# A change to a kernel

A Trainium2 kernel in raw Bass. Each change is traced through the code before it is run; then its result is given, and at the end why.

## The inputs

The reference program's inputs, by name, type and shape:

~~~text
L0_attn_x: float32 [8, 512, 128]
L0_attn_norm_w: float32 [128]
L0_attn_x_proj_w: float32 [136, 128]
L0_attn_dt_proj_w: float32 [128, 8]
L0_attn_dt_proj_b: float32 [128]
L0_attn_A_log: float32 [128, 64]
L0_attn_D: float32 [128]
L0_attn_out_proj_w: float32 [128, 128]
L0_ffn_w_gate: float32 [8, 128]
L0_ffn_W1: float32 [8, 128, 512]
L0_ffn_b1: float32 [8, 512]
L0_ffn_W2: float32 [8, 512, 128]
L0_ffn_b2: float32 [8, 128]
~~~

## The kernel

This version passes the check below. Parts that the changes do not touch are left out, as marked.

~~~python
# ... lines 1 to 3 stand in the diff
ALU = mybir.AluOpType
ACT = mybir.ActivationFunctionType
AXIS_X = mybir.AxisListType.X
F32 = mybir.dt.float32
BF16 = mybir.dt.bfloat16
P = 128
DIM = 128
STATE = 64
CHUNK = 64
TOK = 512
TILES = TOK // P
CHUNKS = TOK // CHUNK
DT_RANK = 8
EXPERTS = 8
HID = 512
KT = HID // P
C_GROUP = 32
C_GROUPS = STATE // C_GROUP
PARTS = 3
GROUP = 8
GROUPS = STATE // GROUP
QUARTER = 16
QUARTERS = STATE // QUARTER
BLOCK = 16
BLOCKS = TOK // BLOCK
PAIRS = P // BLOCK
PLANES = 4
GELU_RING = 4
# ... lines 32 to 38 stand in the diff
    eng.wait_ge(sem, count)
def sandwich_kernel(nc, x, norm_w, x_proj_wT, dt_proj_wT, dt_proj_b, A_log, D, out_proj_wT,
                    w_gateT, W1, b1, W2, b2, ident_in, earlier_in, out):
    B = x.shape[0]
    x_dram = x.rearrange("b (j p) d -> b p j d", p=P)
    out_dram = out.rearrange("b (j p) d -> b p j d", p=P)
    b_planes = [nc.dram_tensor(f"b_planes{i}", [PLANES, QUARTERS, BLOCK, BLOCKS * QUARTER], BF16, kind="Internal").ap()
                for i in range(2)]
    with ExitStack() as ctx:
        def sb(name, shape, dt=F32):
            return ctx.enter_context(nc.sbuf_tensor(name, shape, dt))
# ... lines 50 to 55 left out
        select = sb("select", [PARTS * C_GROUP, C_GROUP], BF16)
        earlier = sb("earlier", [P, EXPERTS, EXPERTS])
        minus_half = sb("minus_half", [P, TILES])
# ... lines 59 to 63 left out
        a_exp = sb("a_exp", [P, STATE])
        a_neg = sb("a_neg", [P, STATE])
        d_skip = sb("d_skip", [P, 1])
        w_out = sb("w_out", [P, DIM])
        w_gate = sb("w_gate", [P, EXPERTS])
        w_up = sb("w_up", [P, EXPERTS, HID])
        b_up = sb("b_up", [P, EXPERTS, KT])
# ... lines 71 to 87 stand in the diff
        rms = sb("rms", [P, TILES])
        rstd_rms = sb("rstd_rms", [P, TILES])
# ... lines 90 to 96 stand in the diff
        gate_e = sb("gate_e", [P, TILES, EXPERTS])
        gate_s = sb("gate_s", [P, TILES])
        gate_r = sb("gate_r", [P, TILES])
        gate_p = sb("gate_p", [P, TILES, EXPERTS])
        above = sb("above", [P, TILES, EXPERTS, EXPERTS])
        tied = sb("tied", [P, TILES, EXPERTS, EXPERTS])
# ... lines 103 to 110 stand in the diff
        low = soft_abs[0:DT_RANK, :]
        xn_blocks = soft_pos
        combineT = soft_pos[0:EXPERTS, :]
        rest = sb("rest", [P, TOK])
        c_hi = sb("c_hi", [STATE, TOK], BF16)
        c_mid = sb("c_mid", [STATE, TOK], BF16)
        c_lo = sb("c_lo", [STATE, TOK], BF16)
        c_parts = [[sb(f"c_parts{i}_{g}", [PARTS * C_GROUP, TOK], BF16) for g in range(C_GROUPS)] for i in range(2)]
        b_part = [sb(f"b_part{s}", [P, QUARTERS, TILES, QUARTER], BF16) for s in range(PARTS)]
        u_part = [sb(f"u_part{s}", [P, TILES, DIM], BF16) for s in range(PARTS)]
        u_rows = sb("u_rows", [P, BLOCKS, DIM], BF16)
        b_spread = [sb(f"b_spread{i}", [P, BLOCK, BLOCKS, QUARTER], BF16) for i in range(2)]
        delta = [sb(f"delta{i}", [P, TOK]) for i in range(2)]
        delta_x = sb("delta_x", [P, TOK])
        decay = [sb(f"decay{i}", [P, CHUNKS * GROUP * CHUNK]) for i in range(2)]
        state = [sb(f"state{i}", [P, CHUNKS * GROUP * CHUNK]) for i in range(2)]
        term = [sb(f"term{i}", [P, TOK]) for i in range(4)]
        y_acc = [sb(f"y_acc{i}", [P, TOK]) for i in range(2)]
        z2T = sb("z2T", [P, TOK])
        hidden = [sb(f"hidden{i}", [P, TOK]) for i in range(GELU_RING)]
        drive = [bank(f"drive{i}") for i in range(2)]
        c_rows = [bank(f"c_rows{i}") for i in range(2)]
        h_bank = [bank(f"h_bank{i}") for i in range(2)]
        y_bank = bank("y_bank")
        misc = bank("misc")
        misc_tok = misc[:, :].rearrange("p (j d) -> p j d", j=TILES)
# ... lines 137 to 142 left out
        ffn_in = sem("ffn_in")
        decay_zeroed = sem("decay_zeroed")
# ... lines 145 to 150 left out
        in_stats = sem("in_stats")
        in_halves = sem("in_halves")
        in_moments = sem("in_moments")
        in_var = sem("in_var")
        in_rstd = sem("in_rstd")
        in_rstd2 = sem("in_rstd2")
        in_rstd2v = sem("in_rstd2v")
        in_rms_e = sem("in_rms_e")
        in_rms = sem("in_rms")
        in_scales = sem("in_scales")
        z_ready = sem("z_ready")
# ... lines 162 to 170 left out
        c_parts_in = sem("c_parts_in")
# ... lines 172 to 178 left out
        u_hi_ready = sem("u_hi_ready")
        u_rest_ready = sem("u_rest_ready")
        u_mid_ready = sem("u_mid_ready")
        u_lo_ready = sem("u_lo_ready")
        u_rows_in = sem("u_rows_in")
        spread_in = [sem(f"spread_in{i}") for i in range(2)]
# ... lines 185 to 191 left out
        delta_ready = sem("delta_ready")
        drive_input_ready = sem("drive_input_ready")
        drive_shown = sem("drive_shown")
        c_shown = sem("c_shown")
        decay_ready = sem("decay_ready")
        scanned = sem("scanned")
        term_ready = sem("term_ready")
        term_added = sem("term_added")
        attn_ready = sem("attn_ready")
        attn_stats = sem("attn_stats")
        attn_halves = sem("attn_halves")
        attn_moments = sem("attn_moments")
        attn_var = sem("attn_var")
        attn_rstd = sem("attn_rstd")
        attn_normed = sem("attn_normed")
        mid_sum = sem("mid_sum")
        mid_stats = sem("mid_stats")
        mid_halves = sem("mid_halves")
        mid_moments = sem("mid_moments")
        mid_var = sem("mid_var")
        mid_rstd = sem("mid_rstd")
        z2_ready = sem("z2_ready")
        z2_turned = sem("z2_turned")
        z2T_ready = sem("z2T_ready")
        gate_shown = sem("gate_shown")
        gate_max_ready = sem("gate_max_ready")
        gate_l_ready = sem("gate_l_ready")
        gate_e_ready = sem("gate_e_ready")
# ... lines 220 to 234 left out
        expert_added = sem("expert_added")
        ffn_stats = sem("ffn_stats")
        ffn_halves = sem("ffn_halves")
        ffn_moments = sem("ffn_moments")
        ffn_var = sem("ffn_var")
        ffn_rstd = sem("ffn_rstd")
        ffn_normed = sem("ffn_normed")
# ... lines 242 to 254 stand in the diff
        @block.sync
        def _(sp):
            sp.dma_start(x_in[0][:, :, :], x_dram[0]).then_inc(x_loaded[0], 16)
            sp.dma_start(ident[:, :], ident_in).then_inc(weights_in, 16)
            for s in range(PARTS):
                sp.dma_start(ident3[C_GROUP * s:C_GROUP * (s + 1), :], ident_in[0:C_GROUP, 0:C_GROUP]).then_inc(weights_in, 16)
            sp.dma_start(w_norm[:, :], norm_w.rearrange("(p a) -> p a", a=1)).then_inc(weights_in, 16)
# ... lines 262 to 270 left out
            def spread(g, par, k, only=range(BLOCK)):
                for t in only:
                    planes = b_planes[par][:, k, t, :].rearrange("(a s) x -> a s x", a=1).to_broadcast([2, PLANES, BLOCKS * QUARTER])
                    sp.dma_start(b_spread[k % 2][t:P:BLOCK, t, :, :].rearrange("s q n -> s (q n)"),
                                 planes).then_inc(spread_in[k % 2], 16)
# ... lines 276 to 295 left out
            spread(0, 0, 0)
            sp.wait_ge(u_lo_ready, 1)
            u_rows_of(0)
            spread(0, 0, 1)
            sp.dma_start(w_up[:, :, :], W1.rearrange("e p h -> p e h")).then_inc(ffn_in, 16)
            sp.dma_start(b_up[:, :, :], b1).then_inc(ffn_in, 16)
# ... lines 302 to 309 stand in the diff
                                 ).then_inc(x_loaded[1 - par], 16)
                if scan:
# ... lines 312 to 318 stand in the diff
                    sp.wait_ge(u_lo_ready, b + 2)
# ... lines 320 to 378 stand in the diff
            nc.scalar.activation(a_exp[:, :], a_log[:, :], ACT.Exp).then_inc(a_exp_done, 1)
            act.wait_ge(a_exp_done, 1)
            nc.scalar.mul(a_neg[:, :], a_exp[:, :], -1.0).then_inc(a_ready, 1)
            def prep(g, par, at):
# ... lines 383 to 417 left out
                if at == 7:
                    act.wait_ge(soft_split, g + 1)
                    nc.scalar.activation(soft_abs[:, :], misc[:, :], ACT.Abs, bias=b_dt[:, :]).then_inc(abs_ready, 1)
                    act.wait_ge(abs_ready, g + 1)
                    nc.scalar.activation(soft_abs[:, :], soft_abs[:, :], ACT.Exp, scale=-1.0).then_inc(soft_exp_ready, 1)
                    act.wait_ge(soft_exp_ready, g + 1)
# ... lines 424 to 430 stand in the diff
                    act.wait_ge(h_shown, unit + 1)
                    if e > 0:
# ... lines 433 to 490 stand in the diff
            pe.wait_ge(select_built, 1)
            def block_tokens(tile, j):
                return tile[:, j * P:(j + 1) * P]
            def prep(g, at, after_post):
                if at == 0:
                    pe.wait_ge(z_ready, g + 1)
# ... lines 497 to 500 left out
                    for j in range(TILES):
                        last = nc.tensor.transpose(misc[:, j * P:(j + 1) * P], zn_tok[:, j, :], ident[:, :])
# ... lines 503 to 526 left out
                if at == 6:
# ... lines 528 to 530 left out
                    for j in range(TILES):
                        last = nc.tensor.transpose(misc[:, j * P:(j + 1) * P], block_tokens(delta_x, j), ident[:, :])
# ... lines 533 to 564 stand in the diff
                        pe.wait_ge(hidden_ready, unit - 1)
                    nc.tensor.matmul(h_bank[k % 2][:, :], w_up[:, e, k * P:(k + 1) * P], z2T[:, :],
                                     start=True, stop=True).then_inc(h_shown, 1)
                def down(e, k):
                    unit = f * EXPERTS * KT + e * KT + k
                    pe.wait_ge(hidden_ready, unit + 1)
                    if k == 0 and e > 0:
                        pe.wait_ge(expert_added, f * EXPERTS + e)
                    for j in range(TILES):
                        last = nc.tensor.matmul(y_tok[:, j, :], hidden[k % GELU_RING][:, j * P:(j + 1) * P],
# ... lines 575 to 641 stand in the diff
                last = nc.vector.memset(decay[i][:, :], 0.0)
            last.then_inc(decay_zeroed, 1)
            for i in range(2):
# ... lines 645 to 681 stand in the diff
                    nc.vector.tensor_tensor(rest[0:STATE, :], misc[0:STATE, :], c_hi[:, :], ALU.subtract).then_inc(c_rest_ready, 1)
                if at == 3:
                    dve.wait_ge(c_mid_ready, g + 1)
                    nc.vector.tensor_tensor(c_lo[:, :], rest[0:STATE, :], c_mid[:, :], ALU.subtract).then_inc(c_lo_ready, 1)
# ... lines 686 to 711 left out
                if at == 9:
                    dve.wait_ge(u_mid_ready, g + 1)
                    nc.vector.tensor_tensor(u_part[2][:, :, :], rest_tok, u_part[1][:, :, :],
                                            ALU.subtract).then_inc(u_lo_ready, 1)
            prep(0, 0, 0, 0)
            dve.wait_ge(weights_in, 16 * WEIGHTS)
            nc.vector.tensor_copy(select[:, :], ident3[:, :]).then_inc(select_built, 1)
# ... lines 719 to 770 stand in the diff
                        nc.vector.reciprocal(gate_r[:, :], gate_s[:, :]).then_inc(gate_r_ready, 1)
                        dve.wait_ge(gate_r_ready, f + 1)
                        nc.vector.tensor_tensor(gate_p[:, :, :], gate_e[:, :, :],
                                                gate_r[:, :].rearrange("p (j a) -> p j a", a=1)
                                                .to_broadcast([P, TILES, EXPERTS]), ALU.mult).then_inc(gate_p_ready, 1)
                        dve.wait_ge(gate_p_ready, f + 1)
                        for j in range(TILES):
# ... lines 778 to 780 left out
                            last = nc.vector.tensor_tensor(tied[:, j, :, :], other, this, ALU.is_equal)
# ... lines 782 to 797 left out
                def add_expert(e):
                    dve.wait_ge(y_added, f * EXPERTS * KT + (e + 1) * KT)
                    dve.wait_ge(ffn_acc_set, f + 1)
                    if e > 0:
                        dve.wait_ge(expert_added, f * EXPERTS + e)
                    for j in range(TILES):
                        last = nc.vector.scalar_tensor_tensor(out=ffn_acc[:, j, :], in0=y_tok[:, j, :],
# ... lines 805 to 840 stand in the diff
    import numpy as np
    import concourse.bacc as bacc
    from concourse.bass_utils import run_bass_kernel_spmd
# ... lines 844 to 863 left out
~~~

## The check

Each version is built for the chip and then run in the instruction-level simulator with its race detector on. The run must end, and the outputs must be finite and agree with the reference within bounds. A version can fail by a data race, a semaphore race, a deadlock, NaN or inf, wrong values, a read of memory that it has not written, or a refusal by the build. The simulator fills memory that was never written with NaN and refuses most reads of bytes that still belong to an earlier tile.

## Change 1, to the kernel above

~~~diff
--- before.py
+++ after.py
@@ -1,3 +1,4 @@
+from collections import namedtuple
 from contextlib import ExitStack
 import concourse.bass as bass
 from concourse import mybir
@@ -32,7 +33,12 @@
 LN_EPS = 1e-5
 RMS_EPS = 1e-6
 STEPS = STATE + GROUP
-EXPERT_AT = [GROUP * (e + 1) + 1 for e in range(EXPERTS)]
+FIRST = GROUP
+EXPERT_AT = [4, 12, 21, 29, 37, 46, 54, 62]
+UP_AT = (0, 1, 3, 4)
+DOWN_AT = (5, 6, 7, 8)
+ADD_AT = 8
+Moments = namedtuple("Moments", "stats mean_sum mean_gap squares mean gap_part within var var_eps rstd")
 def wait_for(eng, sem, count):
     if isinstance(count, int) and count <= 0:
         return
@@ -71,17 +77,12 @@
         w_down = sb("w_down", [P, EXPERTS, KT, DIM])
         b_down = sb("b_down", [EXPERTS, DIM])
         x_in = [sb(f"x_in{i}", [P, TILES, DIM]) for i in range(2)]
-        stats = sb("stats", [P, TILES, 6])
-        mean_sum = sb("mean_sum", [P, TILES])
-        mean_gap = sb("mean_gap", [P, TILES])
-        squares = sb("squares", [P, TILES])
-        mean = sb("mean", [P, TILES])
-        gap_part = sb("gap_part", [P, TILES])
-        within = sb("within", [P, TILES])
-        var = sb("var", [P, TILES])
         rms_eps = sb("rms_eps", [P, TILES])
-        var_eps = sb("var_eps", [P, TILES])
-        rstd = sb("rstd", [P, TILES])
+        def moments(name):
+            return Moments(*[sb(f"{name}_{part}", [P, TILES, 6] if part == "stats" else [P, TILES])
+                             for part in Moments._fields])
+        row_moments = moments("row")
+        ffn_moments_of = moments("ffn")
         rms_t = sb("rms_t", [P, TILES])
         rms_v = sb("rms_v", [P, TILES])
         rms_e = sb("rms_e", [P, TILES])
@@ -90,7 +91,7 @@
         z_tok = sb("z_tok", [P, TILES, DIM])
         zn_tok = sb("zn_tok", [P, TILES, DIM])
         attn_ln = sb("attn_ln", [P, TILES, DIM])
-        x_mid = sb("x_mid", [P, TILES, DIM])
+        x_mid = [sb(f"x_mid{i}", [P, TILES, DIM]) for i in range(2)]
         z2_tok = zn_tok
         gate_max = sb("gate_max", [P, TILES])
         gate_l = sb("gate_l", [P, TILES, EXPERTS])
@@ -103,8 +104,8 @@
         rank = sb("rank", [P, TILES, EXPERTS])
         combine = sb("combine", [P, TILES, EXPERTS])
         ffn_acc = sb("ffn_acc", [P, TILES, DIM])
-        ffn_ln = attn_ln
-        out_tile = sb("out_tile", [P, TILES, DIM])
+        ffn_ln = ffn_acc
+        out_tile = attn_ln
         xnT = sb("xnT", [P, TOK])
         soft_pos = sb("soft_pos", [P, TOK])
         soft_abs = sb("soft_abs", [P, TOK])
@@ -242,13 +243,14 @@
         out_ready = sem("out_ready")
         out_stored = sem("out_stored")
         block = ctx.enter_context(nc.Block())
-        def beats(eng, beat):
-            beat(0, 0, 0, post=False)
+        def beats(eng, start, beat):
+            start(0, 0)
+            beat(0, 0, 0, ffn=False)
             with eng.Fori(1, B // 2) as i:
                 beat(2 * i - 1, i - 1, 1)
                 beat(2 * i, i, 0)
-            beat(B - 1, B // 2 - 1, 1, prep=False)
-            beat(B, B // 2, 0, scan=False, prep=False)
+            beat(B - 1, B // 2 - 1, 1, more=False)
+            beat(B, B // 2, 0, scan=False, more=False)
         WEIGHTS = 13
         U_LOADS = 7
         SPREAD_LOADS = BLOCK
@@ -302,8 +304,10 @@
             for e in range(EXPERTS):
                 sp.dma_start(w_down[:, e, :, :], W2[e].rearrange("(k p) d -> p k d", p=P)).then_inc(ffn_in, 16)
             sp.dma_start(b_down[:, :], b2).then_inc(ffn_in, 16)
-            def beat(b, half, par, post=True, scan=True, prep=True):
-                if post and prep:
+            def start(b, par):
+                pass
+            def beat(b, half, par, ffn=True, scan=True, more=True):
+                if ffn and more:
                     nxt = b + 1 if isinstance(b, int) else sp.snap(b + 1)
                     sp.wait_ge(mid_sum, b)
                     sp.dma_start(x_in[1 - par][:, :, :], x_dram[bass.ds(nxt, 1)].rearrange("a p j d -> (a p) j d")
@@ -312,7 +316,7 @@
                     for k in range(2, QUARTERS):
                         sp.wait_ge(drive_shown, b * STATE + (k - 1) * QUARTER)
                         spread(b, par, k)
-                if prep:
+                if more:
                     c_parts_of(b + 1, 1 - par)
                     b_planes_of(b + 1, 1 - par)
                     sp.wait_ge(b_stored, 16 * PLANES * QUARTERS * (b + 2))
@@ -320,59 +324,58 @@
                     spread(b + 1, 1 - par, 0)
                     sp.wait_ge(drive_shown, (b + 1) * STATE)
                     u_rows_of(b + 1)
-                    spread(b + 1, 1 - par, 1, range(BLOCK - 1))
-                if post:
+                    spread(b + 1, 1 - par, 1, range(BLOCK if isinstance(b, int) and b == 0 else BLOCK - 1))
+                if ffn:
                     done = b - 1 if isinstance(b, int) else sp.snap(b - 1)
                     sp.wait_ge(out_ready, b)
                     sp.dma_start(out_dram[bass.ds(done, 1)].rearrange("a p j d -> (a p) j d"), out_tile[:, :, :]
                                  ).then_inc(out_stored, 16)
                     sp.wait_ge(out_stored, 16 * b)
-                if prep:
+                if more and ffn:
                     spread(b + 1, 1 - par, 1, range(BLOCK - 1, BLOCK))
-            beats(sp, beat)
+            beats(sp, start, beat)
         FFN_LOADS = 3 + EXPERTS
+        PREP_AT = (5, 9, 25, 28, 34, 37, 43, 47, 52, 55)
         @block.gpsimd
         def _(pool):
             nc.gpsimd.memset(rms_eps[:, :], RMS_EPS)
             nc.gpsimd.memset(minus_half[:, :], -0.5).then_inc(half_set, 1)
             pool.wait_ge(half_set, 1)
+            def power(m, var_sem, rstd_sem, count):
+                pool.wait_ge(var_sem, count)
+                nc.gpsimd.tensor_tensor(m.rstd[:, :], m.var_eps[:, :], minus_half[:, :], ALU.pow).then_inc(rstd_sem, 1)
             def prep_rstd(g):
-                pool.wait_ge(in_var, g + 1)
-                nc.gpsimd.tensor_tensor(rstd[:, :], var_eps[:, :], minus_half[:, :], ALU.pow).then_inc(in_rstd, 1)
+                m = row_moments
+                power(m, in_var, in_rstd, g + 1)
                 pool.wait_ge(in_rstd, g + 1)
-                nc.gpsimd.tensor_tensor(rms_t[:, :], rstd[:, :], rstd[:, :], ALU.mult).then_inc(in_rstd2, 1)
+                nc.gpsimd.tensor_tensor(rms_t[:, :], m.rstd[:, :], m.rstd[:, :], ALU.mult).then_inc(in_rstd2, 1)
                 pool.wait_ge(in_rstd2, g + 1)
-                nc.gpsimd.tensor_tensor(rms_v[:, :], rms_t[:, :], var[:, :], ALU.mult).then_inc(in_rstd2v, 1)
+                nc.gpsimd.tensor_tensor(rms_v[:, :], rms_t[:, :], m.var[:, :], ALU.mult).then_inc(in_rstd2v, 1)
                 pool.wait_ge(in_rstd2v, g + 1)
                 nc.gpsimd.tensor_tensor(rms_e[:, :], rms_v[:, :], rms_eps[:, :], ALU.add).then_inc(in_rms_e, 1)
                 pool.wait_ge(in_rms_e, g + 1)
                 nc.gpsimd.tensor_tensor(rms[:, :], rms_e[:, :], minus_half[:, :], ALU.pow).then_inc(in_rms, 1)
                 pool.wait_ge(in_rms, g + 1)
-                nc.gpsimd.tensor_tensor(rstd_rms[:, :], rms[:, :], rstd[:, :], ALU.mult).then_inc(in_scales, 1)
+                nc.gpsimd.tensor_tensor(rstd_rms[:, :], rms[:, :], m.rstd[:, :], ALU.mult).then_inc(in_scales, 1)
             prep_rstd(0)
-            def beat(b, half, par, post=True, scan=True, prep=True):
-                f = b - 1
+            def start(b, par):
+                pass
+            def beat(b, half, par, ffn=True, scan=True, more=True):
                 if scan:
                     pool.wait_ge(skip_ready, b + 1)
-                if post:
-                    pool.wait_ge(attn_var, f + 1)
-                    nc.gpsimd.tensor_tensor(rstd[:, :], var_eps[:, :], minus_half[:, :], ALU.pow).then_inc(attn_rstd, 1)
-                    pool.wait_ge(mid_var, f + 1)
-                    nc.gpsimd.tensor_tensor(rstd[:, :], var_eps[:, :], minus_half[:, :], ALU.pow).then_inc(mid_rstd, 1)
-                for n in range(STATE if scan else 0):
-                    if scan:
+                    for n in range(STATE):
                         done = b * STATE + n
                         pool.wait_ge(term_ready, done + 1)
                         wait_for(pool, term_added, done)
                         nc.gpsimd.tensor_tensor(y_acc[par][:, :], y_acc[par][:, :], term[n % 4][:, :],
                                                 ALU.add).then_inc(term_added, 1)
-                    if prep and n == 3:
-                        prep_rstd(b + 1)
-                if post:
-                    pool.wait_ge(ffn_var, f + 1)
-                    nc.gpsimd.tensor_tensor(rstd[:, :], var_eps[:, :], minus_half[:, :],
-                                            ALU.pow).then_inc(ffn_rstd, 1)
-            beats(pool, beat)
+                        if more and n == PREP_AT[0] + 1:
+                            prep_rstd(b + 1)
+                    power(row_moments, attn_var, attn_rstd, b + 1)
+                    power(row_moments, mid_var, mid_rstd, b + 1)
+                if ffn:
+                    power(ffn_moments_of, ffn_var, ffn_rstd, b)
+            beats(pool, start, beat)
         @block.scalar
         def _(act):
             act.wait_ge(weights_in, 16 * WEIGHTS)
@@ -424,7 +427,20 @@
                     nc.scalar.activation(soft_abs[:, :], soft_abs[:, :], ACT.Ln, bias=1.0).then_inc(soft_ready, 1)
             for at in range(10):
                 prep(0, 0, at)
-            def beat(b, half, par, post=True, scan=True, prep_=True):
+            def decays(r, par, g, first, last):
+                for n in range(GROUP * g + first, GROUP * g + last):
+                    out = decay[g % 2][:, :].rearrange("p (c n t) -> p c n t", n=GROUP, t=CHUNK)
+                    nc.scalar.activation(out[:, :, n % GROUP, 1:CHUNK],
+                                         delta[par][:, :].rearrange("p (c t) -> p c t", t=CHUNK)[:, :, 1:CHUNK],
+                                         ACT.Exp, scale=a_neg[:, n:n + 1]).then_inc(decay_ready, 1)
+            def start(b, par):
+                act.wait_ge(delta_ready, b + 1)
+                act.wait_ge(decay_zeroed, 1)
+                decays(b, par, 0, 0, GROUP)
+                decays(b, par, 1, 0, GROUP)
+            prep_at = (16, 19, 24, 27, 33, 35, 41, 44, 50, 53)
+            decays_at = (0, 8, 16, 24, 32, 40, 49, 57)
+            def beat(b, half, par, ffn=True, scan=True, more=True):
                 f = b - 1
                 def gelu(e, k):
                     unit = f * EXPERTS * KT + e * KT + k
@@ -433,58 +449,43 @@
                         act.wait_ge(y_added, unit + 1 - GELU_RING)
                     nc.scalar.activation(hidden[k % GELU_RING][:, :], h_bank[k % 2][:, :], ACT.Gelu,
                                          bias=b_up[:, e, k:k + 1]).then_inc(hidden_ready, 1)
-                if scan:
-                    act.wait_ge(delta_ready, b + 1)
-                if post:
+                if ffn:
                     act.wait_ge(ffn_in, 16 * FFN_LOADS)
-                def decays(g, first, last):
-                    for n in range(GROUP * g + first, GROUP * g + last):
-                        out = decay[g % 2][:, :].rearrange("p (c n t) -> p c n t", n=GROUP, t=CHUNK)
-                        nc.scalar.activation(out[:, :, n % GROUP, 1:CHUNK],
-                                             delta[par][:, :].rearrange("p (c t) -> p c t", t=CHUNK)[:, :, 1:CHUNK],
-                                             ACT.Exp, scale=a_neg[:, n:n + 1]).then_inc(decay_ready, 1)
-                behind = {3: (1,), 4: (3,), 5: (5,), 6: (7,), 7: (9,)}
-                at_end = {2: (0,), 3: (2,), 4: (4,), 5: (6,), 6: (8,)}
-                if scan:
-                    if not (isinstance(b, int) and b == 0):
-                        act.wait_ge(scanned, b * STATE - GROUP)
-                    else:
-                        act.wait_ge(decay_zeroed, 1)
-                    decays(0, 0, GROUP)
-                for period in range(GROUPS + 1):
-                    more = scan and period + 1 < GROUPS
-                    if more:
-                        if period > 0:
-                            act.wait_ge(scanned, b * STATE + period * GROUP)
-                        elif not (isinstance(b, int) and b == 0):
-                            act.wait_ge(scanned, b * STATE)
-                        if post and period == 1:
-                            act.wait_ge(gate_l_ready, f + 1)
-                            nc.scalar.activation(gate_e[:, :, :], gate_l[:, :, :], ACT.Exp).then_inc(gate_e_ready, 1)
-                        decays(period + 1, 0, 3)
-                    elif post and period == 1:
+                for pos in range(STEPS):
+                    for j, at in enumerate(decays_at):
+                        first = 2 * (pos - at)
+                        if first not in range(0, GROUP, 2):
+                            continue
+                        if j + 2 < GROUPS and scan:
+                            g = j + 2
+                            if first == 0:
+                                act.wait_ge(scanned, b * STATE + GROUP * (g - 1))
+                            decays(b, par, g, first, first + 2)
+                        elif j + 2 >= GROUPS and more:
+                            g = j + 2 - GROUPS
+                            if first == 0 and g == 0:
+                                act.wait_ge(delta_ready, b + 2)
+                            if first == 0:
+                                act.wait_ge(scanned, (b + 1) * STATE + GROUP * (g - 1))
+                            decays(b + 1, 1 - par, g, first, first + 2)
+                    if ffn and pos == 1:
+                        act.wait_ge(z2_turned, f + 1)
+                        nc.scalar.copy(z2T[:, :], misc[:, :]).then_inc(z2T_ready, 1)
+                    if ffn and pos == 3:
                         act.wait_ge(gate_l_ready, f + 1)
                         nc.scalar.activation(gate_e[:, :, :], gate_l[:, :, :], ACT.Exp).then_inc(gate_e_ready, 1)
-                    if post and period > 0:
+                    if more and pos in prep_at:
+                        prep(b + 1, 1 - par, prep_at.index(pos))
+                    if ffn and pos in EXPERT_AT:
                         for k in range(KT):
-                            gelu(period - 1, k)
-                    if prep_:
-                        for at in behind.get(period, ()):
-                            prep(b + 1, 1 - par, at)
-                    if more:
-                        decays(period + 1, 3, GROUP)
-                    if prep_:
-                        for at in at_end.get(period, ()):
-                            prep(b + 1, 1 - par, at)
-                    if post and period == 0:
-                        act.wait_ge(z2_turned, f + 1)
-                        nc.scalar.copy(z2T[:, :], misc[:, :]).then_inc(z2T_ready, 1)
-                    if post and period == 1:
+                            gelu(EXPERT_AT.index(pos), k)
+                    if ffn and pos == 8:
                         act.wait_ge(combine_turned, f + 1)
                         nc.scalar.copy(combineT, misc[0:EXPERTS, :]).then_inc(combineT_ready, 1)
+                    if ffn and pos == 10:
                         act.wait_ge(bias_shown, f + 1)
                         nc.scalar.copy(ffn_acc[:, :, :], misc_tok).then_inc(ffn_acc_set, 1)
-            beats(act, lambda b, half, par, post=True, scan=True, prep=True: beat(b, half, par, post, scan, prep))
+            beats(act, start, beat)
         @block.tensor
         def _(pe):
             pe.wait_ge(weights_in, 16 * WEIGHTS)
@@ -533,32 +534,38 @@
                     last.then_inc(u_turned, 1)
             for at in range(7):
                 prep(0, at, False)
-            def beat(b, half, par, post=True, scan=True, prep_=True):
+            def show_drive(r, step):
+                g, w = step // GROUP, step % CHUNKS
+                k, first = GROUP * g // QUARTER, GROUP * g % QUARTER
+                if w == 0 and first == 0:
+                    pe.wait_ge(spread_in[k % 2], 16 * SPREAD_LOADS * (2 * r + k // 2 + 1))
+                wait_for(pe, scanned, r * STATE + step - 1)
+                bank_view = drive[step % 2][:, :].rearrange("p (n j t) -> p j n t", n=GROUP, j=TILES)
+                for j in range(TILES):
+                    q = TILES * w + j
+                    last = nc.tensor.matmul(bank_view[:, j, :, :], u_rows[:, q, :],
+                                            b_spread[k % 2][:, :, q, first:first + GROUP].rearrange("p t n -> p n t"),
+                                            start=True, stop=True)
+                last.then_inc(drive_shown, 1)
+            def show_c(r, par, n):
+                wait_for(pe, term_ready, r * STATE + n - 1)
+                nc.tensor.matmul(c_rows[n % 2][:, :],
+                                 select[:, n % C_GROUP:n % C_GROUP + 1].to_broadcast([PARTS * C_GROUP, P]),
+                                 c_parts[par][n // C_GROUP][:, :], start=True, stop=True).then_inc(c_shown, 1)
+            def states(r, par, step):
+                if step == 0:
+                    pe.wait_ge(c_parts_in, 16 * PARTS * C_GROUPS * (r + 1))
+                    pe.wait_ge(u_rows_in, 16 * U_LOADS * (r + 1))
+                if step < STATE:
+                    show_drive(r, step)
+                if step >= GROUP:
+                    show_c(r, par, step - GROUP)
+            def start(b, par):
+                for step in range(FIRST):
+                    states(b, par, step)
+            prep_at = (14, 16, 22, 30, 38, 41, 48)
+            def beat(b, half, par, ffn=True, scan=True, more=True):
                 f = b - 1
-                def show_drive(step):
-                    g, w = step // GROUP, step % CHUNKS
-                    k, first = GROUP * g // QUARTER, GROUP * g % QUARTER
-                    if w == 0 and first == 0:
-                        pe.wait_ge(spread_in[k % 2], 16 * SPREAD_LOADS * (2 * b + k // 2 + 1))
-                    wait_for(pe, scanned, b * STATE + step - 1)
-                    bank_view = drive[step % 2][:, :].rearrange("p (n j t) -> p j n t", n=GROUP, j=TILES)
-                    for j in range(TILES):
-                        q = TILES * w + j
-                        last = nc.tensor.matmul(bank_view[:, j, :, :], u_rows[:, q, :],
-                                                b_spread[k % 2][:, :, q, first:first + GROUP].rearrange("p t n -> p n t"),
-                                                start=True, stop=True)
-                    last.then_inc(drive_shown, 1)
-                def show_c(n):
-                    wait_for(pe, term_ready, b * STATE + n - 1)
-                    nc.tensor.matmul(c_rows[n % 2][:, :],
-                                     select[:, n % C_GROUP:n % C_GROUP + 1].to_broadcast([PARTS * C_GROUP, P]),
-                                     c_parts[par][n // C_GROUP][:, :], start=True, stop=True).then_inc(c_shown, 1)
-                def states(step):
-                    if scan:
-                        if step < STATE:
-                            show_drive(step)
-                        if step >= GROUP:
-                            show_c(step - GROUP)
                 def up(e, k):
                     unit = f * EXPERTS * KT + e * KT + k
                     if e > 0 or k >= 2:
@@ -575,67 +582,54 @@
                                                 w_down[:, e, k, :], start=(k == 0 and j == 0), stop=(k == KT - 1),
                                                 skip_group_check=True)
                     last.then_inc(y_added, 1)
-                if scan:
-                    pe.wait_ge(c_parts_in, 16 * PARTS * C_GROUPS * (b + 1))
-                    pe.wait_ge(u_rows_in, 16 * U_LOADS * (b + 1))
-                prep_at = (22, 24, 30, 38, 46, 48, 55)
-                n = 0
-                while n < STEPS:
-                    if post and n == 1:
-                        pe.wait_ge(term_added, b * STATE)
-                        pe.wait_ge(u_hi_ready, b + (1 if scan else 0))
-                        pe.wait_ge(u_rest_ready, b + (1 if scan else 0))
-                        for j in range(TILES):
-                            last = nc.tensor.matmul(misc_tok[:, j, :], y_acc[1 - par][:, j * P:(j + 1) * P],
-                                                    w_out[:, :], start=True, stop=True)
-                        last.then_inc(attn_ready, 1)
-                    if post and n == 7:
+                for pos in range(STEPS):
+                    if ffn and pos == 1:
                         pe.wait_ge(z2_ready, f + 1)
                         pe.wait_ge(attn_normed, f + 1)
                         for j in range(TILES):
                             last = nc.tensor.transpose(misc[:, j * P:(j + 1) * P], z2_tok[:, j, :], ident[:, :])
                         last.then_inc(z2_turned, 1)
-                    if post and n == 8:
+                    if ffn and pos == 3:
                         pe.wait_ge(z2T_ready, f + 1)
                         for j in range(TILES):
                             last = nc.tensor.matmul(misc_gate[:, j, :], z2T[:, j * P:(j + 1) * P], w_gate[:, :],
                                                     start=True, stop=True)
                         last.then_inc(gate_shown, 1)
-                    if post and n == 15:
+                    if ffn and pos == 8:
                         pe.wait_ge(combine_ready, f + 1)
                         pe.wait_ge(gate_l_ready, f + 1)
                         for j in range(TILES):
                             last = nc.tensor.transpose(misc[0:EXPERTS, j * P:(j + 1) * P], combine[:, j, :], ident[:, :])
                         last.then_inc(combine_turned, 1)
+                    if ffn and pos == 11:
                         pe.wait_ge(combineT_ready, f + 1)
                         for j in range(TILES):
                             last = nc.tensor.matmul(misc_tok[:, j, :], combineT[:, j * P:(j + 1) * P], b_down[:, :],
                                                     start=True, stop=True)
                         last.then_inc(bias_shown, 1)
-                    if prep_ and n in prep_at:
-                        prep(b + 1, prep_at.index(n), post)
-                    if post and n in EXPERT_AT:
-                        e = EXPERT_AT.index(n)
-                        if e == 0:
-                            pe.wait_ge(ffn_in, 16 * FFN_LOADS)
-                        up(e, 0)
-                        up(e, 1)
-                        states(n)
-                        up(e, 2)
-                        states(n + 1)
-                        up(e, 3)
-                        states(n + 2)
-                        down(e, 0)
-                        down(e, 1)
-                        states(n + 3)
-                        down(e, 2)
-                        states(n + 4)
-                        down(e, 3)
-                        n += 5
-                        continue
-                    states(n)
-                    n += 1
-            beats(pe, lambda b, half, par, post=True, scan=True, prep=True: beat(b, half, par, post, scan, prep))
+                    if scan and pos == 67:
+                        pe.wait_ge(term_added, (b + 1) * STATE)
+                        pe.wait_ge(u_hi_ready, b + (2 if more else 1))
+                        pe.wait_ge(u_rest_ready, b + (2 if more else 1))
+                        for j in range(TILES):
+                            last = nc.tensor.matmul(misc_tok[:, j, :], y_acc[par][:, j * P:(j + 1) * P],
+                                                    w_out[:, :], start=True, stop=True)
+                        last.then_inc(attn_ready, 1)
+                    if more and pos in prep_at:
+                        prep(b + 1, prep_at.index(pos), ffn)
+                    if ffn:
+                        for e, at in enumerate(EXPERT_AT):
+                            if pos - at in DOWN_AT:
+                                down(e, DOWN_AT.index(pos - at))
+                            if pos == at == EXPERT_AT[0]:
+                                pe.wait_ge(ffn_in, 16 * FFN_LOADS)
+                            if pos - at in UP_AT:
+                                up(e, UP_AT.index(pos - at))
+                    if scan and pos + FIRST < STEPS:
+                        states(b, par, pos + FIRST)
+                    if more and pos + FIRST >= STEPS:
+                        states(b + 1, 1 - par, pos + FIRST - STEPS)
+            beats(pe, start, beat)
         @block.vector
         def _(dve):
             for i in range(2):
@@ -645,37 +639,37 @@
                 last = nc.vector.memset(b_spread[i][:, :, :, :].rearrange("p t q n -> p (t q n)").bitcast(F32), 0.0)
             last = nc.vector.memset(u_rows[96:P, :, :].rearrange("p q d -> p (q d)").bitcast(F32), 0.0)
             last.then_inc(spread_zeroed, 1)
-            def token_stats(src, stats_sem, halves_sem, moments_sem, var_sem, count):
+            def token_stats(m, src, stats_sem, halves_sem, moments_sem, var_sem, count):
                 for j in range(TILES):
-                    last = nc.vector.bn_stats(stats[:, j, :], src[:, j, :])
+                    last = nc.vector.bn_stats(m.stats[:, j, :], src[:, j, :])
                 last.then_inc(stats_sem, 1)
                 dve.wait_ge(stats_sem, count)
-                nc.vector.tensor_tensor(mean_sum[:, :], stats[:, :, 1], stats[:, :, 4], ALU.add)
-                nc.vector.tensor_tensor(mean_gap[:, :], stats[:, :, 1], stats[:, :, 4], ALU.subtract)
-                nc.vector.tensor_tensor(squares[:, :], stats[:, :, 2], stats[:, :, 5], ALU.add).then_inc(halves_sem, 1)
+                nc.vector.tensor_tensor(m.mean_sum[:, :], m.stats[:, :, 1], m.stats[:, :, 4], ALU.add)
+                nc.vector.tensor_tensor(m.mean_gap[:, :], m.stats[:, :, 1], m.stats[:, :, 4], ALU.subtract)
+                nc.vector.tensor_tensor(m.squares[:, :], m.stats[:, :, 2], m.stats[:, :, 5], ALU.add).then_inc(halves_sem, 1)
                 dve.wait_ge(halves_sem, count)
-                nc.vector.tensor_scalar(mean[:, :], mean_sum[:, :], 0.5, None, ALU.mult)
-                nc.vector.scalar_tensor_tensor(out=gap_part[:, :], in0=mean_gap[:, :], scalar=0.25, in1=mean_gap[:, :],
+                nc.vector.tensor_scalar(m.mean[:, :], m.mean_sum[:, :], 0.5, None, ALU.mult)
+                nc.vector.scalar_tensor_tensor(out=m.gap_part[:, :], in0=m.mean_gap[:, :], scalar=0.25, in1=m.mean_gap[:, :],
                                                op0=ALU.mult, op1=ALU.mult)
-                nc.vector.tensor_scalar(within[:, :], squares[:, :], 1.0 / DIM, None, ALU.mult).then_inc(moments_sem, 1)
+                nc.vector.tensor_scalar(m.within[:, :], m.squares[:, :], 1.0 / DIM, None, ALU.mult).then_inc(moments_sem, 1)
                 dve.wait_ge(moments_sem, count)
-                nc.vector.tensor_tensor(var[:, :], within[:, :], gap_part[:, :], ALU.add)
-                nc.vector.scalar_tensor_tensor(out=var_eps[:, :], in0=within[:, :], scalar=LN_EPS, in1=gap_part[:, :],
+                nc.vector.tensor_tensor(m.var[:, :], m.within[:, :], m.gap_part[:, :], ALU.add)
+                nc.vector.scalar_tensor_tensor(out=m.var_eps[:, :], in0=m.within[:, :], scalar=LN_EPS, in1=m.gap_part[:, :],
                                                op0=ALU.add, op1=ALU.add).then_inc(var_sem, 1)
-            def normalise(dst, src, scale):
+            def normalise(m, dst, src, scale):
                 for j in range(TILES):
-                    last = nc.vector.tensor_scalar(dst[:, j, :], src[:, j, :], mean[:, j:j + 1], scale[:, j:j + 1],
+                    last = nc.vector.tensor_scalar(dst[:, j, :], src[:, j, :], m.mean[:, j:j + 1], scale[:, j:j + 1],
                                                    ALU.subtract, ALU.mult)
                 return last
             def prep(g, half_g, par, at):
                 if at == 0:
                     dve.wait_ge(x_loaded[par], 16 * (half_g + 1))
-                    token_stats(x_in[par], in_stats, in_halves, in_moments, in_var, g + 1)
+                    token_stats(row_moments, x_in[par], in_stats, in_halves, in_moments, in_var, g + 1)
                 if at == 1:
                     dve.wait_ge(in_scales, g + 1)
                     wait_for(dve, z_turned, g)
-                    normalise(z_tok, x_in[par], rstd)
-                    normalise(zn_tok, x_in[par], rstd_rms).then_inc(z_ready, 1)
+                    normalise(row_moments, z_tok, x_in[par], row_moments.rstd)
+                    normalise(row_moments, zn_tok, x_in[par], rstd_rms).then_inc(z_ready, 1)
                 if at == 2:
                     dve.wait_ge(c_hi_ready, g + 1)
                     wait_for(dve, u_lo_ready, g)
@@ -719,52 +713,57 @@
             for at in range(1, 10):
                 prep(0, 0, 0, at)
             dve.wait_ge(a_ready, 1)
-            def beat(b, half, par, post=True, scan=True, prep_=True):
+            def state_of(r, step):
+                g, w = step // GROUP, step % CHUNKS
+                if w == 0:
+                    dve.wait_ge(decay_ready, r * STATE + GROUP * (g + 1))
+                    wait_for(dve, term_ready, r * STATE + GROUP * (g - 1))
+                dve.wait_ge(drive_shown, r * STATE + step + 1)
+                part = bass.ts(w, GROUP * CHUNK)
+                nc.vector.tensor_tensor_scan(state[g % 2][:, part], decay[g % 2][:, part], drive[step % 2][:, :],
+                                             0.0, ALU.mult, ALU.add).then_inc(scanned, 1)
+            def term_of(r, n):
+                done = r * STATE + n
+                g = n // GROUP
+                dve.wait_ge(c_shown, done + 1)
+                if n % GROUP == 0:
+                    dve.wait_ge(scanned, r * STATE + GROUP * (g + 1))
+                wait_for(dve, term_added, done - 3)
+                states = state[g % 2][:, :].rearrange("p (c n t) -> p c n t", n=GROUP, t=CHUNK)
+                nc.vector.tensor_tensor(term[n % 4][:, :].rearrange("p (c t) -> p c t", t=CHUNK),
+                                        states[:, :, n % GROUP, :],
+                                        c_rows[n % 2][:, :].rearrange("p (c t) -> p c t", t=CHUNK),
+                                        ALU.mult).then_inc(term_ready, 1)
+            def start(b, par):
+                for step in range(FIRST):
+                    state_of(b, step)
+            def beat(b, half, par, ffn=True, scan=True, more=True):
                 f = b - 1
-                def state_of(step):
-                    g, w = step // GROUP, step % CHUNKS
-                    if w == 0:
-                        dve.wait_ge(decay_ready, b * STATE + GROUP * (g + 1))
-                        wait_for(dve, term_ready, b * STATE + GROUP * (g - 1))
-                    dve.wait_ge(drive_shown, b * STATE + step + 1)
-                    part = bass.ts(w, GROUP * CHUNK)
-                    nc.vector.tensor_tensor_scan(state[g % 2][:, part], decay[g % 2][:, part], drive[step % 2][:, :],
-                                                 0.0, ALU.mult, ALU.add).then_inc(scanned, 1)
-                def term_of(n):
-                    done = b * STATE + n
-                    g = n // GROUP
-                    dve.wait_ge(c_shown, done + 1)
-                    if n % GROUP == 0:
-                        dve.wait_ge(scanned, b * STATE + GROUP * (g + 1))
-                    wait_for(dve, term_added, done - 3)
-                    states = state[g % 2][:, :].rearrange("p (c n t) -> p c n t", n=GROUP, t=CHUNK)
-                    nc.vector.tensor_tensor(term[n % 4][:, :].rearrange("p (c t) -> p c t", t=CHUNK),
-                                            states[:, :, n % GROUP, :],
-                                            c_rows[n % 2][:, :].rearrange("p (c t) -> p c t", t=CHUNK),
-                                            ALU.mult).then_inc(term_ready, 1)
-                def post_step(at):
+                def close(at):
+                    m = row_moments
                     if at == 0:
-                        dve.wait_ge(attn_ready, f + 1)
-                        token_stats(misc_tok, attn_stats, attn_halves, attn_moments, attn_var, f + 1)
+                        dve.wait_ge(attn_ready, b + 1)
+                        token_stats(m, misc_tok, attn_stats, attn_halves, attn_moments, attn_var, b + 1)
                     if at == 1:
-                        dve.wait_ge(attn_rstd, f + 1)
-                        normalise(attn_ln, misc_tok, rstd).then_inc(attn_normed, 1)
-                        dve.wait_ge(attn_normed, f + 1)
-                        nc.vector.tensor_tensor(x_mid[:, :, :], attn_ln[:, :, :], x_in[1 - par][:, :, :],
+                        dve.wait_ge(attn_rstd, b + 1)
+                        normalise(m, attn_ln, misc_tok, m.rstd).then_inc(attn_normed, 1)
+                        dve.wait_ge(attn_normed, b + 1)
+                        nc.vector.tensor_tensor(x_mid[par][:, :, :], attn_ln[:, :, :], x_in[par][:, :, :],
                                                 ALU.add).then_inc(mid_sum, 1)
-                        dve.wait_ge(mid_sum, f + 1)
-                        token_stats(x_mid, mid_stats, mid_halves, mid_moments, mid_var, f + 1)
+                        dve.wait_ge(mid_sum, b + 1)
+                        token_stats(m, x_mid[par], mid_stats, mid_halves, mid_moments, mid_var, b + 1)
                     if at == 2:
-                        dve.wait_ge(mid_rstd, f + 1)
-                        normalise(z2_tok, x_mid, rstd).then_inc(z2_ready, 1)
-                    if at == 3:
+                        dve.wait_ge(mid_rstd, b + 1)
+                        normalise(m, z2_tok, x_mid[par], m.rstd).then_inc(z2_ready, 1)
+                def gate(at):
+                    if at == 0:
                         dve.wait_ge(gate_shown, f + 1)
                         nc.vector.tensor_reduce(gate_max[:, :], misc_gate, AXIS_X, ALU.max).then_inc(gate_max_ready, 1)
                         dve.wait_ge(gate_max_ready, f + 1)
                         nc.vector.tensor_tensor(gate_l[:, :, :], misc_gate,
                                                 gate_max[:, :].rearrange("p (j a) -> p j a", a=1)
                                                 .to_broadcast([P, TILES, EXPERTS]), ALU.subtract).then_inc(gate_l_ready, 1)
-                    if at == 4:
+                    if at == 1:
                         dve.wait_ge(gate_e_ready, f + 1)
                         nc.vector.tensor_reduce(gate_s[:, :], gate_e[:, :, :], AXIS_X, ALU.add).then_inc(gate_s_ready, 1)
                         dve.wait_ge(gate_s_ready, f + 1)
@@ -805,36 +804,41 @@
                                                               scalar=combine[:, j, e:e + 1], in1=ffn_acc[:, j, :],
                                                               op0=ALU.mult, op1=ALU.add)
                     last.then_inc(expert_added, 1)
-                def finish():
-                    dve.wait_ge(expert_added, (f + 1) * EXPERTS)
-                    token_stats(ffn_acc, ffn_stats, ffn_halves, ffn_moments, ffn_var, f + 1)
-                    dve.wait_ge(ffn_rstd, f + 1)
-                    normalise(ffn_ln, ffn_acc, rstd).then_inc(ffn_normed, 1)
-                    dve.wait_ge(ffn_normed, f + 1)
-                    if not prep_:
-                        dve.wait_ge(out_stored, 16 * f)
-                    nc.vector.tensor_tensor(out_tile[:, :, :], ffn_ln[:, :, :], x_mid[:, :, :],
-                                            ALU.add).then_inc(out_ready, 1)
-                post_at = (2, 4, 6, 8, 10)
-                prep_at = (11, 16, 33, 36, 41, 45, 50, 54, 57, 60)
-                for step in range(STEPS):
-                    if scan and step >= GROUP and step % GROUP == 0:
-                        term_of(step - GROUP)
-                    if scan and step < STATE:
-                        state_of(step)
-                    if scan and step >= GROUP and step % GROUP > 0:
-                        term_of(step - GROUP)
-                    if post and step in post_at:
-                        post_step(post_at.index(step))
-                    if prep_ and step in prep_at:
-                        prep(b + 1, half + par, 1 - par, prep_at.index(step))
-                    if post and step > 2 * GROUP and step % GROUP == 1:
-                        add_expert(step // GROUP - 2)
-                if post:
-                    add_expert(EXPERTS - 1)
-                if post:
-                    finish()
-            beats(dve, lambda b, half, par, post=True, scan=True, prep=True: beat(b, half, par, post, scan, prep))
+                def finish(at):
+                    m = ffn_moments_of
+                    if at == 0:
+                        dve.wait_ge(expert_added, (f + 1) * EXPERTS)
+                        token_stats(m, ffn_acc, ffn_stats, ffn_halves, ffn_moments, ffn_var, f + 1)
+                    if at == 1:
+                        dve.wait_ge(ffn_rstd, f + 1)
+                        normalise(m, ffn_ln, ffn_acc, m.rstd).then_inc(ffn_normed, 1)
+                        dve.wait_ge(ffn_normed, f + 1)
+                        if not more:
+                            dve.wait_ge(out_stored, 16 * f)
+                        nc.vector.tensor_tensor(out_tile[:, :, :], ffn_ln[:, :, :], x_mid[1 - par][:, :, :],
+                                                ALU.add).then_inc(out_ready, 1)
+                for pos in range(STEPS):
+                    step = pos + FIRST
+                    if scan and step < STEPS:
+                        if step % GROUP == 0:
+                            term_of(b, step - GROUP)
+                        if step < STATE:
+                            state_of(b, step)
+                        if step % GROUP > 0:
+                            term_of(b, step - GROUP)
+                    if more and step >= STEPS:
+                        state_of(b + 1, step - STEPS)
+                    if scan and pos in (67, 69, 71):
+                        close((67, 69, 71).index(pos))
+                    if ffn and pos in (2, 4):
+                        gate((2, 4).index(pos))
+                    if more and pos in PREP_AT:
+                        prep(b + 1, half + par, 1 - par, PREP_AT.index(pos))
+                    if ffn and pos - ADD_AT in EXPERT_AT:
+                        add_expert(EXPERT_AT.index(pos - ADD_AT))
+                    if ffn and pos in (70, 71):
+                        finish((70, 71).index(pos))
+            beats(dve, start, beat)
 _INS = ['L0_attn_x', 'L0_attn_norm_w', 'x_proj_wT', 'dt_proj_wT', 'L0_attn_dt_proj_b', 'L0_attn_A_log', 'L0_attn_D',
         'out_proj_wT', 'w_gateT', 'L0_ffn_W1', 'b1_cols', 'L0_ffn_W2', 'L0_ffn_b2', 'ident', 'earlier']
 def kernel(**inputs):
~~~

### Trace

1. Hunks in order.
 - Imports `namedtuple`. The constants become `FIRST`=8, `EXPERT_AT`=[4,12,21,29,37,46,54,62], `UP_AT`, `DOWN_AT`, `ADD_AT`=8.
 - SBUF: the statistics tiles are doubled as `row_moments` and `ffn_moments_of`; `x_mid` has two slots; `ffn_ln` aliases `ffn_acc`; `out_tile` aliases `attn_ln`.
 - `beats` gains `start` and renames its flags.
 - SP: the held-back last `spread` load now applies only where `more and ffn`.
 - Pool: attn and mid powers move to the end of the scan of the same batch; `PREP_AT` is new.
 - ACT: a loop over `pos`, with decays running two groups ahead and across batches; prep is at (16,19,24,...).
 - PE: states run 8 steps ahead; projection is at 67; prep is at (14,16,22,30,38,41,48); ups and downs are spread over positions.
 - DVE: `close` at 67, 69, 71; `gate` at 2, 4; `finish` at 70, 71; adds at `EXPERT_AT`+8.

2. Space. One `x_mid` tile is added (4·128·4 = 2048 B per partition) and one `out_tile` removed (2048 B). The second statistics set adds 96 + 9·16 = 240 B. Growth is small, and no total can be formed.

3. Does `out_tile = attn_ln` overwrite a tile still being stored? In beat b, `close(1)` writes `attn_ln` at 69 and waits `mid_sum` after reading it; `finish(1)` writes the same bytes at 71. The next writer is `close(1)` of beat b+1. Before that, SP does `sp.wait_ge(out_stored, 16 * b)` and only then issues the sixteenth load of k=1. PE waits for all 16 at step 16, and DVE waits `drive_shown` from it long before 69. With `more` false, `finish` waits `out_stored, 16 * f`. In beat B-1 the prior store was gated in beat B-2 in the same way. This closes.

4. Do `spread_in[1]` counts hold? Batch 1 is loaded from beat 0 with `range(BLOCK)`, 16 loads. Later batches get 15 + 1. Each batch has two odd quarters, matching `2 * r + k // 2 + 1`. They agree.

5. Shared `row_moments`. Prep statistics are at 5, and Pool writes `rstd` after n=6, which needs term 6 (DVE position 6) and `in_var` (position 5). DVE consumes at 9 after `in_scales`. The attn power follows `attn_var`; the mid power follows `mid_var`, which DVE reaches only after waiting `attn_normed`. Pool's order attn, mid, ffn matches DVE's 67, 69, 70. `finish` uses its own set, so position 70 does not disturb the mean needed at 71. No fault here.

6. The bank `misc` around the projection. PE at 67 waits `term_added`, `u_hi_ready` and `u_rest_ready`. Term 63 is DVE step 71, position 63, so 67 is reachable. At position 1 PE waits `attn_normed` before overwriting `misc`, so DVE's reads are finished.

7. Front of an ffn beat, b=1. ACT position 0 needs scanned ≥ 72, done in beat 0. PE position 1 turns z2, ACT position 1 copies, PE position 3 shows the gate, DVE position 2 waits for it after state 10 and term 2. PE position 2 needs only state 8 and term 0, from DVE position 0. ACT position 3 needs `gate_l_ready`; DVE position 4 then needs `gate_e_ready`. This runs.

8. Expert 0. ACT position 4 runs all four gelus in one go, so it stays there until PE issues up(0,3) at position 4+4=8. PE at 8 first waits `combine_ready`, from DVE position 4, which is reachable. ACT continues to 8 and 10, and PE's bias at 11 feeds ACT 10. DVE position 12 then adds expert 0 after down(0,3), PE position 12. Good.

9. Expert 1. ACT reaches position 12 and runs gelu(1,0..3), each with `act.wait_ge(h_shown, unit + 1)`. PE issues the ups at 12, 13, 15 and 16. So ACT cannot leave position 12 until PE has issued up(1,3) at position 16. Within PE's position 16 the order is: first `if more and pos in prep_at: prep(b + 1, prep_at.index(pos), ffn)`, which is stage 1; only then the expert loop with up(1,3).

10. What can PE stage 1 need? Stage 0, at PE position 14, transposes `zn_tok` over all four 128-column pieces of `misc`, the full 2 KiB bank. Its result must be drained before anything downstream uses it or overwrites the bank. Who can drain it before PE stage 1?
 - Pool cannot: the Trainium skill's PSUM page states that GpSimd and DMA cannot touch PSUM.
 - DVE stage 1 is printed in full and only normalises into `z_tok` and `zn_tok`, ahead of `z_ready`. DVE stage 2 waits `c_hi_ready`, a later product, and is at position 25.
 - That leaves ACT stages 0 or later, the first at ACT position 16, after gelu(1,3) at 12.

11. The body of PE stage 1 is left out, so its exact wait is not visible. All eight banks are named: two each of `drive`, `c_rows` and `h_bank`, then `y_bank` and `misc`. The first seven are busy with scan and experts. A stage 1 that works on the drained transpose or reuses `misc` must follow the ACT drain. The old schedule fits this: PE stages 0 and 1 at 22 and 24 lay between expert 1 (17 to 21) and expert 2 (25), and ACT stage 0 followed gelu(1), so no up was held behind stage 1.

12. The cycle: PE position 16, stage 1, waits for ACT stage 0 (ACT position 16). ACT is held at position 12 by `h_shown` of up(1,3). up(1,3) stands behind stage 1 in PE's program. The skill's TensorE page gives matmuls program order and lets only weight loads be pulled ahead, and ScalarE is strict FIFO, so neither can pass the block. Does any other engine supply `h_shown`? Only `up` increments it. The cycle stays closed.

13. Does it arise earlier? Beat 0 has ffn false, so ACT makes no gelu and reaches prep 0 at 16 freely. Beat 1, the first with both ffn and `more`, is the first to meet it.

14. Another place of the same kind: PE stage 5 at 41 precedes up(4,3), also at 41 (37+4), while ACT stage 6 is at 41, after gelu(4) at 37. Its hidden waits do not settle it. The stages at 22 and 30 sit behind ACT 19 and 24, before gelu(2) and gelu(3), and are clear.

15. Remaining. `ffn_ln = ffn_acc` normalises in place elementwise; the next ACT write at position 10 follows bias, `combineT` and the next DVE gate work, so it is ordered after the `out_tile` read. `x_mid[1 - par]` at 71 is the previous batch's slot, and `close` writes `x_mid[par]`. Both are sound.

16. Weighing: aliases and counters close. The ordering of PE stage 1 against up(1,3), while ACT sits in gelu(1), gives a circular wait on every schedule in beat 1, provided stage 1 follows the drain of `misc`, which the printed lines leave only to ACT. The forecast is a deadlock.

Verdict before the run: it deadlocks (chance of passing: 13 in 100).

### Result

The version deadlocked.

~~~text
DeadlockException: Deadlock detected!
simulate(): machine quiescent with 13 timeline(s) still parked — deadlock:
  Core 0: PE waits for ACT, ACT waits for PE.
  The program has branches, so an instruction said to be still to come may never run.
  Core 0: PE is stuck at I-3510 (Matmult, kernel.py:508): xn_ready (Sem122) is 2 and must be >= 3. ACT I-1917 (Activation, kernel.py:390) would add 1, but comes 9 instructions after I-1905, where ACT is stuck; 1 more instruction would add to it.
  Core 0: ACT is stuck at I-1905 (EventSemaphore, just before kernel.py:450): h_shown (Sem192) is 7 and must be >= 8. PE I-3317 (Matmult, kernel.py:573) adds 1 on each pass of its loop, and PE is stuck in that loop at I-3510; 127 more instructions would add to it.
  Core 0: PL is stuck at I-883 (EventSemaphore, just before kernel.py:370): term_ready (Sem158) is 80 and must be >= 81. DVE I-6675 (TensorTensor, kernel.py:733) adds 1 on each pass of its loop, and DVE is stuck in that loop at I-6881; 191 more instructions would add to it.
  Core 0: SP is stuck at I-283 (DMACopy, kernel.py:276): drive_shown (Sem154) is 88 and must be >= 96. PE I-3269 (Mat
~~~

## Trying a fix

Steps 9 to 12 found this fault. PE's `xn_ready` is 2, needing 3, at stage 1; ACT's `h_shown` is 7, needing 8, which up(1,3) supplies. The expert loop must precede prep, which also covers step 14's likely repeat: stage 5 before up(4,3) at 41.

~~~diff
--- before.py
+++ after.py
@@ -616,6 +616,4 @@
                                                     w_out[:, :], start=True, stop=True)
                         last.then_inc(attn_ready, 1)
-                    if more and pos in prep_at:
-                        prep(b + 1, prep_at.index(pos), ffn)
                     if ffn:
                         for e, at in enumerate(EXPERT_AT):
@@ -626,4 +624,6 @@
                             if pos - at in UP_AT:
                                 up(e, UP_AT.index(pos - at))
+                    if more and pos in prep_at:
+                        prep(b + 1, prep_at.index(pos), ffn)
                     if scan and pos + FIRST < STEPS:
                         states(b, par, pos + FIRST)
~~~

At 16 and 41 PE issues the fourth up before prep, so ACT can finish its gelus and reach stages 0 and 6. The ups moved at 22, 30 and 38 wait only for earlier gelus, no down shares a prep position, and experts leave `misc` alone. No count or space changes. Left-out stage bodies could still hide a later cycle or a race, which is the main risk. Chance of passing: 84 in 100.

The patched version passed the check.

The run confirms that the patched version completes and agrees with the reference; it was not run on a chip. Issuing the expert loop before `prep` cures the cycle at 16. It gives up issuing stages 1, 2, 3, 4 and 5 ahead of the ups at 16, 22, 30, 38 and 41. That the ups at 22, 30 and 38 may go first rests on the printed wait of `up`; whether the move at 41 was needed rests on left-out waits, as "likely" says. No run tested any of them alone. Moving stage 1 to a later `prep_at` position, past up(1,3), is another place to mend.

## Why change 1 failed

The deciding rule is from the code: an engine's stream must not wait on a product that its peer issues only after an instruction which itself needs something later in this engine's stream. Before the change, PE stages 0 and 1 at 22 and 24 lay after expert 1 (17 to 21) and before expert 2 (25), so every up of expert 1 was already issued.

A chip would hang too: the TensorE page keeps matmuls in program order, letting only weight loads be pulled ahead, and ScalarE is strict FIFO.

The trace in hindsight. The forecast was right. Steps 9 to 12 decided it, and step 13 rightly named beat 1. Steps 10 to 12 inferred the left-out wait of stage 1 from who can drain `misc`; the message settles it as a wait for a product of ACT. Step 14's second suspicion, PE stage 5 at 41 ahead of up(4,3), was not run, because the first cycle stops the kernel. The patched version reverses that order, so its pass does not show whether the old one would have hung. The clearance of 22 and 30 also rested on hidden waits; the patched version keeps both positions, with the ups there issued first.

To carry over. When work is respread over positions on several engines, check each inserted stage against a multi-part block on the peer: if the peer's block needs a part issued after the stage, the stage must not wait on what the peer does after that block.
